# Masked cross-attention, then shared and top-two routed expert feed-forward layers

A Trainium2 kernel in Tile, and a series of changes to it. Each change is traced through the code, then its result is given.

The kernel works through 16 chunks of 512 tokens as a software pipeline: `plan` puts each call on a numbered step with `at`, six units to a chunk and two chunks to a value of `e`. TensorE forms scores in PSUM and adds the negated row maxima with a matmul against `negb`; ScalarE takes the exponentials, VectorE transposes them and TensorE multiplies by the values. Each `e` is then normalised, gated, scattered by expert pair into pages in DRAM, and passed through a shared expert by `shs`, `sha` and `shz`. `routed_all` afterwards runs the pages through weights picked by loaded expert numbers and adds the rows into `out`. Semaphores derived from the tile accesses order the engines, and each tag of a pool has a small number of slots that its tiles take in code order.

## The inputs

The reference program's inputs, by name, type and shape:

~~~text
x: float32 [128, 64, 128]
ctx_1024: float32 [128, 64, 128]
mask_BxS2_ik0: int32 [128, 64]
g_xattn: float32 [1]
g_ffn: float32 [1]
L0_xattn_WQ: float32 [128, 128]
L0_xattn_WK: float32 [128, 128]
L0_xattn_WV: float32 [128, 128]
L0_xattn_WO: float32 [128, 128]
L0_ffn_gate_w: float32 [8, 128]
L0_ffn_gate_b: float32 [8]
L0_ffn_w1: float32 [8, 128, 128]
L0_ffn_b1: float32 [8, 128]
L0_ffn_w3: float32 [8, 128, 128]
L0_ffn_b3: float32 [8, 128]
L0_ffn_w2: float32 [8, 128, 128]
L0_ffn_b2: float32 [8, 128]
L0_ffn_ws1: float32 [256, 128]
L0_ffn_bs1: float32 [256]
L0_ffn_ws3: float32 [256, 128]
L0_ffn_bs3: float32 [256]
L0_ffn_ws2: float32 [128, 256]
L0_ffn_bs2: float32 [128]
~~~

## The kernel

This version passes the check below. Parts that the changes do not touch are left out, as marked.

~~~python
import math
from contextlib import ExitStack
import numpy as np
import concourse.bass as bass
import concourse.tile as tile
from concourse import mybir
F32 = mybir.dt.float32
FR = mybir.dt.float32r
BF = mybir.dt.bfloat16
HP = mybir.dt.float16
I32 = mybir.dt.int32
AF = mybir.ActivationFunctionType
ALU = mybir.AluOpType
AX = mybir.AxisListType
PSUM = bass.MemoryType.PSUM
DRAM = bass.MemoryType.DRAM
NB, S, D = 128, 64, 128
T = NB * S
CB = 8
CT = CB * S
NCH = NB // CB
ST = 2 * CT
NPAIR = 28
ROW = 132
DUMP = 8 * 128
QSC = 16.0
BIG = 60000.0
def constants():
# ... lines 29 to 53 left out
    h2["frep"] = np.tile(np.where(k32[:, None] > k32[None, :], -BIG, 0.0), (1, CT // 32))
# ... lines 55 to 69 left out
PACKS, OFF = constants()
CENT = np.eye(128, dtype=np.float32) - np.float32(1.0 / 128.0)
OPT = {}
class K:
    def __init__(s, ctx, tc, A, nch):
        s.ctx, s.tc, s.nc, s.A, s.nch = ctx, tc, tc.nc, A, nch
        e = ctx.enter_context
        s.cp = e(tc.tile_pool(name="cp", bufs=1))
        s.dr = e(tc.tile_pool(name="dr", bufs=2, space=DRAM))
        s.steps = {}
        s.st = {c: {} for c in range(nch)}
        s.sx = {e: {} for e in range(nch // 2)}
        s.mvs, s.kins = {}, {}
    def at(s, n, f):
        s.steps.setdefault(n, []).append(f)
    def const(s, n):
        if n == "cent":
            return s.w3[:, 2]
        nm, o, w = OFF[n]
        return s.packs[nm][:, o:o + w]
    def masks(s, i):
        fr, kr = OFF["frep"], OFF["krep"]
        q = s.nc.scalar.dma_start if i == 0 else (lambda a, b: s.sync(a, b, 0))
        q(s.Kx[i][96:128].rearrange("p a b t -> p (a b) t"),
                    s.A["cm"][:, kr[1]:kr[1] + kr[2]].unsqueeze(1).to_broadcast([32, 16, CT]))
        q(s.Qs[i][96:128], s.A["cm"][:, fr[1]:fr[1] + fr[2]].unsqueeze(1).to_broadcast([32, 4, CT]))
    def setup(s):
        nc, A, cp, tp = s.nc, s.A, s.cp, s.tp
        s.Qs, s.Kx, s.Vx, s.oh = [], [], [], []
        for i in range(2):
            s.Qs.append(s.kp.tile([128, 4, CT], HP, tag=f"Qs{i}", name=f"Qs{i}"))
            s.Kx.append(s.kp.tile([128, 4, 4, CT], HP, tag=f"Kx{i}", name=f"Kx{i}"))
            s.Vx.append(s.kp.tile([128, 2 * CB, 4, 36], F32, tag=f"Vx{i}", name=f"Vx{i}"))
            s.oh.append(s.kp.tile([48, 16, 32], BF, tag=f"oh{i}", name=f"oh{i}"))
        s.packs = {}
        s.w3 = cp.tile([128, 3, 128], F32, name="w3s")
        s.packs["cf"] = cp.tile([128, PACKS["cf"].shape[1]], F32, name="cf")
        s.packs["ch"] = cp.tile([128, PACKS["ch"].shape[1]], HP, name="ch")
        s.wts = cp.tile([128, 3, 128], F32, name="wts3")
        s.wv, s.wo, s.wop = s.wts[:, 0], s.wts[:, 1], s.wts[:, 2]
        mi = tp.tile([128, 256], I32, name="mi")
        g2 = tp.tile([128, 2], F32, name="g2")
        m3 = tp.tile([48, 8, 32], I32, name="m3")
# ... lines 113 to 127 left out
        s.wqc = cp.tile([128, 128], F32, name="wqc")
        s.proj(0, "k")
        s.qkout(0, "k")
        wps = s.po.tile([128, 512], F32, tag="po", name="wps")
# ... lines 132 to 144 left out
        s.negb = cp.tile([128, 128], FR, name="negb")
        nc.vector.tensor_copy(s.negb, s.const("negi"))
        s.nm = cp.tile([128, 256], F32, name="nm")
        nc.vector.tensor_scalar(s.nm, mi, 0.0, 1.0 / (math.sqrt(8.0) * QSC * QSC), ALU.is_equal, ALU.mult)
        s.scale2(0)
        s.tg = cp.tile([128, 2], F32, name="tg")
        nc.scalar.activation(s.tg, g2, AF.Tanh)
        s.ones3 = cp.tile([3, 128], BF, name="ones3")
        nc.vector.memset(s.ones3, 1.0)
        s.mf = cp.tile([48, 8, 32], F32, name="mf")
        nc.vector.tensor_scalar(s.mf, m3, 0.0, None, ALU.not_equal)
        s.meanfix(0)
    def vinit(s, i):
        s.nc.gpsimd.memset(s.Vx[i], 0.0)
        for g in range(4):
            s.nc.gpsimd.memset(s.Vx[i][g * 32:g * 32 + 32, :, g, 32:36], 1.0)
    def setup2(s):
        nc = s.nc
        s.masks(1)
        kv = s.Kx[1].rearrange("p a b t -> p (a b t)").bitcast(F32)
        with s.tc.issue_after(s.rx0):
            nc.gpsimd.memset(kv[0:96], 0.0)
            s.vinit(1)
    def load_c(s, c, part=3):
        st = s.st[c]
        for i, (n, a) in enumerate((("cT", "ctxT"), ("xT", "xT"))):
            if part >> i & 1:
                st[n] = s.io.tile([128, CT], F32, tag=n, name=f"{n}{c}")
                s.sync(st[n], s.A[a][:, c * CT:(c + 1) * CT], c - 3)
    def sync(s, dst, src, after=None):
        k = max([a for a in s.kins if after is not None and a <= max(after, 0)], default=None)
        with (ExitStack() if k is None else s.tc.issue_after(s.kins[k])):
            return s.nc.sync.dma_start(dst, src)
    def load_x(s, e):
        st = s.sx[e]
        st["x"] = s.io.tile([128, 8, 128], F32, tag="x", name=f"x{e}", bufs=3)
        s.sync(st["x"], s.A["x"][e * ST:(e + 1) * ST, :].rearrange("(t p) d -> p t d", p=128), 2 * e - 4)
    def proj(s, c, o):
        nc, st = s.nc, s.st[c]
        n, w = ("xT", s.wqc) if o == "q" else ("cT", s.w3[:, 1])
        oh = st[o + "h"] = s.wk.tile([128, CT], HP, tag=o + "h", name=f"{o}h{c}")
        ol = st[o + "l"] = s.wk.tile([128, CT], HP, tag=o + "l", name=f"{o}l{c}")
        p = s.pp.tile([128, 512], F32, tag="pm", name=f"p{o}{c}")
        nc.tensor.matmul(p, w, st[n], start=True, stop=True)
        f = s.wk.tile([128, 512], F32, tag="pf", name=f"f{o}{c}")
        nc.scalar.activation(f, p, AF.Copy, scale=QSC)
        nc.scalar.activation(oh, p, AF.Copy, scale=QSC)
        (nc.gpsimd if c else nc.vector).tensor_tensor(ol, f, oh, ALU.subtract)
    def vproj(s, c):
        nc, st = s.nc, s.st[c]
        st["v"] = s.wk.tile([128, 4, 128], F32, tag="v", name=f"v{c}")
        p = s.pp.tile([128, 4, 128], F32, tag="pm", name=f"pv{c}")
        for j in range(4):
            nc.tensor.matmul(p[:, j], st["cT"][:, j * 128:(j + 1) * 128], s.wv, start=True, stop=True, skip_group_check=True)
        nc.scalar.copy(st["v"], p)
    def qkout(s, c, o):
        st = s.st[c]
        d = st[o + "d"] = s.dr.tile([4, 3, 32, CT], HP, tag=o + "d", name=f"{o}d{c}")
        for part, n in enumerate("hhl" if o == "q" else "hlh"):
            s.nc.sync.dma_start(d[:, part], st[o + n])
    def vout(s, c):
        st = s.st[c]
        st["vd"] = s.dr.tile([4, 128, 128], F32, tag="vd", name=f"vd{c}")
        s.nc.sync.dma_start(st["vd"].rearrange("t p c -> p t c"), st["v"])
    def kin(s, c):
        kx = s.Kx[c % 2]
        for h in range(4):
            k = s.nc.sync.dma_start(kx[h * 24:h * 24 + 24, :, h, :], s.st[c]["kd"][h].rearrange("a (d g) t -> (a d) g t", g=4))
        s.kins[c] = k.ins
    def qin(s, c):
        s.nc.sync.dma_start(s.Qs[c % 2][0:96], s.st[c]["qd"].rearrange("h a (d g) t -> (h a d) g t", g=4))
    def vin(s, c):
        for g in range(4):
            s.nc.sync.dma_start(s.Vx[c % 2][g * 32:(g + 1) * 32, :, g, 0:32],
                                s.st[c]["vd"].rearrange("t (x k) (g c) -> k (t x) g c", k=32, g=4)[:, :, g, :])
    def mv(s, i):
        if i not in s.mvs:
            s.mvs[i] = s.sm.tile([128, 2, 8, 2], F32, tag="mv", name=f"mv{i}", bufs=3)
        return s.mvs[i]
    def stats1(s, e, R):
        if OPT.get("st1act", 0) and e:
            nc, st = s.nc, s.sx[e]
            if R == 0:
                st["m1"] = s.sm.tile([128, 2, 8], F32, tag="m1", name=f"m1{e}")
            m, sl = st["m1"], slice(R * 2, R * 2 + 2)
            jk = s.sm.tile([128, 128], F32, tag="jk", name=f"jk{e}{R}", bufs=1)
            for t in range(R * 2, R * 2 + 2):
                nc.scalar.activation(jk, st["x"][:, t], AF.Copy, accum_out=m[:, 0, t:t + 1])
            nc.gpsimd.tensor_scalar(m[:, 0, sl], m[:, 0, sl], -1.0 / 128, None, ALU.mult)
            for t in range(R * 2, R * 2 + 2):
                nc.scalar.activation(jk, st["x"][:, t], AF.Square, bias=m[:, 0, t:t + 1], accum_out=m[:, 1, t:t + 1])
            nc.gpsimd.tensor_scalar(s.mv(e - 2)[:, 0, sl, 1], m[:, 1, sl], 1.0 / 128, None, ALU.mult)
            return
        s.stats(s.sx[e]["x"], s.mv(e - 2)[:, 0], R, f"a{e}")
    def stats2(s, e, R):
        s.stats(s.sx[e]["x1"], s.mv(e)[:, 1], R, f"b{e}")
    def stats(s, src, mv, R, nm):
        for j in range(R * 2, R * 2 + 2):
            bn = s.sm.tile([128, 6], F32, tag="bn" + nm[0], name=f"bn{nm}{j}")
            s.nc.vector.bn_stats(bn, src[:, j, :])
            s.nc.vector.bn_aggr(mv[:, j, :], bn)
    def rstd(s, i):
        V = s.nc.vector
        sl = slice(0 if i + 2 < s.nch // 2 else 1, 2 if i >= 0 else 1)
        n = sl.stop - sl.start
        v = s.mv(i)[:, sl, :, 1]
        tl = lambda t, dt=F32: s.sm.tile([128, 2, 8], dt, tag="rs" + t, name=f"rs{t}{i}")[:, sl]
        h, gi, y, a = tl("h"), tl("g", I32), tl("y"), tl("a")
        V.tensor_scalar(h, v, 1e-5, 0.5, ALU.add, ALU.mult)
        V.tensor_scalar(gi, h.bitcast(I32), 1, None, ALU.arith_shift_right)
        V.tensor_scalar(y.bitcast(I32), gi, -1.0, float(0x5F3759DF - 0x400000 - 2**31), ALU.mult, ALU.add)
        for _ in range(3):
            V.tensor_tensor(a, y, y, ALU.mult)
            V.tensor_tensor(a, a, h, ALU.mult)
            V.scalar_tensor_tensor(y, a, 1.5, y, ALU.subtract, ALU.mult)
        if sl.start == 0:
            s.sx[i + 2]["r1"] = y[:, 0]
        if sl.stop == 2:
            s.sx[i]["r2"] = y[:, n - 1]
    def scale(s, e):
        nc, st = s.nc, s.sx[e]
        st["rx"] = s.sm.tile([128, 8, 4], F32, tag="rx", name=f"rx{e}")
        i = nc.gpsimd.tensor_tensor(st["rx"], st["r1"].unsqueeze(2).to_broadcast([128, 8, 4]),
                                s.const("rexp").unsqueeze(1).to_broadcast([128, 8, 4]), ALU.mult)
        if e == 0:
            s.rx0 = i.ins
    def scale2(s, e):
        nc, st = s.nc, s.sx[e]
        p = s.pp.tile([128, 512], F32, tag="pm", name=f"psc{e}")
        nc.tensor.matmul(p[:, :32], s.const("rsel"), st["rx"].rearrange("p a b -> p (a b)"), start=True, stop=True)
        st["sc"] = s.sm.tile([128, 32], F32, tag="sc", name=f"sc{e}")
        nc.vector.tensor_tensor(st["sc"], p[:, :32], s.nm[:, e * 32:(e + 1) * 32], ALU.mult)
    def meanfix(s, c):
        nc, st, sx = s.nc, s.st[c], s.sx[c // 2]
        cs = s.sm.tile([128, 16], F32, tag="cs", name=f"cs{c}")
        (nc.gpsimd if OPT.get("mfp", 0) else nc.vector).tensor_reduce(cs, st["cT"].rearrange("p (a k) -> p a k", k=32), AX.X, ALU.add)
        if c % 2 == 0:
            sx["cd"] = s.sm.tile([128, 16], F32, tag="cd", name=f"cd{c}")
        cv = cs.rearrange("p (b h) -> p b h", h=2)
        nc.gpsimd.tensor_tensor(sx["cd"][:, (c % 2) * 8:(c % 2) * 8 + 8], cv[:, :, 1], cv[:, :, 0], ALU.subtract)
    def meanfix2(s, e):
        nc, st = s.nc, s.sx[e]
        p = s.pp.tile([128, 512], F32, tag="pm", name=f"pmf{e}")
        nc.tensor.matmul(p[:, :16], s.wv, st["cd"], start=True, stop=True)
        st["vm"] = s.sm.tile([128, 3, 16], F32, tag="vm", name=f"vm{e}")
        nc.scalar.activation(st["vm"], p[:, :16].unsqueeze(1).to_broadcast([128, 3, 16]), AF.Copy, scale=1.0 / 64.0)
    def meanfix3(s, e):
        nc, st = s.nc, s.sx[e]
        p2 = s.pp.tile([128, 512], F32, tag="pm", name=f"pmg{e}")
        nc.tensor.matmul(p2[:48, :128], st["vm"].rearrange("p a b -> p (a b)"), s.wo, start=True, stop=True)
        tl = lambda t, dt: s.sm.tile([48, 128], dt, tag=t, name=f"{t}{e}", bufs=1)
# ... lines 296 to 302 left out
        st["w3"] = s.sm.tile([48, 128], BF, tag="w3", name=f"w3{e}")
        nc.gpsimd.tensor_scalar(w, h2, pc[:48, 1:2], None, ALU.mult)
        nc.gpsimd.tensor_tensor(st["w3"], w, t1, ALU.subtract)
    def onehot(s, e):
        s.nc.gpsimd.tensor_tensor(s.oh[e % 2],
                                  s.const("osel")[:48].unsqueeze(2).to_broadcast([48, 16, 32]),
                                  s.mf[:, e, :].unsqueeze(1).to_broadcast([48, 16, 32]), ALU.mult)
    def unit(s, n):
        return n // 6, (n // 3) % 2, n % 3
    def S_(s, n):
# ... lines 313 to 316 left out
        p = s.ps.tile([128, 512], F32, tag="S", name=f"S{n}")
        if u == 0:
# ... lines 319 to 324 left out
            nc.tensor.matmul(p, s.const("fdiag"), s.const("irep"), start=False, stop=False, skip_group_check=True)
        else:
            for bb in range(2):
                t = (Q * 4 + (u - 1) * 2 + bb) * 64
                for g in range(4):
                    nc.tensor.matmul(p[g * 32:g * 32 + 32, bb * 256:bb * 256 + 256], qs[:, g, t + 32:t + 64],
                                     kx[:, g, :, t:t + 64], start=(bb == 0), stop=False, skip_group_check=True,
                                     tile_position=(0, g * 32))
        h = 16 if u == 0 else 8
        mx = s.sm.tile([128, 16], FR, tag="mx", name=f"mx{n}", bufs=4)
        nc.vector.tensor_reduce(mx[:, :h], p.rearrange("p (h k) -> p h k", h=h), AX.X, ALU.max)
        st["S", Q, u] = p, mx
    def X_(s, n):
# ... lines 338 to 340 left out
        p, mx = st["S", Q, u]
        h = 16 if u == 0 else 8
        nc.tensor.matmul(p, s.negb, mx[:, :h].unsqueeze(2).to_broadcast([128, h, 512 // h]), start=False, stop=True, skip_group_check=True)
        if u < 2:
            for n in ("E", "T"):
                st[n, Q, u] = s.wk.tile([128, 4, 4, 32 + 32 * u], F32, tag=f"{n}{u}", name=f"{n}{u}{c}_{Q}")
        E = st["E", Q, min(u, 1)]
        for b in (range(4) if u == 0 else range(2 * u - 2, 2 * u)):
            k = (((c % 2) * 2 + Q) * 2 + (u > 0)) * 4 + b
            sc = s.sx[c // 2]["sc"][:, k:k + 1]
            src = p[:, b * 128:(b + 1) * 128] if u == 0 else p[:, (b % 2) * 256:(b % 2 + 1) * 256]
            nc.scalar.activation(E[:, b], src.rearrange("p (h k) -> p h k", h=4), AF.Exp, scale=sc)
    def T_(s, c, Q, u):
        st = s.st[c]
        f = lambda n: st[n, Q, min(u, 1)].rearrange("p a b c -> p (a b c)")[:, max(u - 1, 0) * 512:max(u - 1, 0) * 512 + 512]
        s.nc.vector.transpose(f("T"), f("E"))
    def AV(s, c, Q, hf):
        nc, st = s.nc, s.st[c]
        vx, ET = s.Vx[c % 2], st["T", Q, hf]
        if hf == 0:
            st["a", Q] = s.pa.tile([128, 2, 4, 36], F32, tag="A", name=f"A{c}_{Q}")
        a = st["a", Q]
        for h in range(4):
            for kb in range(hf + 1):
                for b in range(4):
                    v = vx[:, (Q * 4 + b) * 2 + kb].rearrange("p g c -> p (g c)")[:, h::4]
                    nc.tensor.matmul(a[b * 32:b * 32 + 32, hf, h], ET[:, b, h, kb * 32:kb * 32 + 32], v,
                                     start=(hf == 0 and h == 0), stop=(hf == 1 and kb == 1 and h == 3),
                                     skip_group_check=True, tile_position=(0, b * 32))
    def N_(s, e, R):
        nc, sx = s.nc, s.sx[e]
        a = s.st[e * 2 + R // 2]["a", R % 2].rearrange("p t h (g c) -> p (t h g) c", c=9)
        r = s.sm.tile([128, 32], F32, tag="rc", name=f"rc{e}_{R}")
        nc.vector.reciprocal(r, a[:, :, 8])
        sx["An", R] = s.wk.tile([128, 2, 128], F32, tag="An", name=f"An{e}_{R}")
        nc.vector.tensor_tensor(sx["An", R].rearrange("p t (w c) -> p (t w) c", c=8), a[:, :, 0:8],
                                r.unsqueeze(2).to_broadcast([128, 32, 8]), ALU.mult)
    def Y_(s, e, R):
        nc, sx = s.nc, s.sx[e]
        p = sx["po", R] = s.po.tile([128, 4, 128], F32, tag="po", name=f"po{e}_{R}")
        for j in range(2):
            nc.tensor.transpose(p[:, j], sx["An", R][:, j], s.const("ident"))
        sx["AT", R] = s.wk.tile([128, 2, 128], F32, tag="AT", name=f"AT{e}_{R}")
        nc.scalar.copy(sx["AT", R], p[:, 0:2])
    def W_(s, e, R):
        nc, st = s.nc, s.sx[e]
        p = st["po", R]
        for j in range(2):
            nc.tensor.matmul(p[:, 2 + j], st["AT", R][:, j], s.wop, start=(j == 0), stop=(j == 1), skip_group_check=True)
        nc.tensor.matmul(p[:, 2], s.oh[e % 2][:, R * 4:R * 4 + 4].rearrange("p b q -> p (b q)"), st["w3"], start=False, stop=True, skip_group_check=True)
        if R == 0:
            st["x1"] = s.wk.tile([128, 8, 128], F32, tag="x1", name=f"x1{e}", bufs=2)
        sl = slice(R * 2, R * 2 + 2)
        nc.vector.scalar_tensor_tensor(st["x1"][:, sl], p[:, 2:4], s.tg[:, 0:1], st["x"][:, sl], ALU.mult, ALU.add)
    def norm2(s, e):
        nc, st = s.nc, s.sx[e]
        r = st["r2"]
        nb = s.sm.tile([128, 8], F32, tag="nb", name=f"nb{e}")
        nc.vector.scalar_tensor_tensor(nb, s.mv(e)[:, 1, :, 0], -1.0, r, ALU.mult, ALU.mult)
        nc.vector.tensor_scalar(nb, nb, 1.0, None, ALU.add)
        st["rw"] = s.wk.tile([128, 8, ROW], F32, tag="rw", name=f"rw{e}", bufs=3)
        for t in range(8):
            nc.scalar.activation(st["rw"][:, t, 0:128], st["x1"][:, t], AF.Identity, bias=nb[:, t:t + 1], scale=r[:, t:t + 1])
    def xpose(s, e, hf):
        nc, st = s.nc, s.sx[e]
        if hf == 0:
            st["xf"] = s.wk.tile([128, ST], F32, tag="xf", name=f"xf{e}")
        p = s.po.tile([128, 4, 128], F32, tag="po", name=f"pt{e}{hf}")
        for j in range(4):
            nc.tensor.transpose(p[:, j], st["rw"][:, hf * 4 + j, 0:128], s.const("ident"))
        nc.scalar.copy(st["xf"][:, hf * 512:hf * 512 + 512], p.rearrange("p a b -> p (a b)"))
    def logits(s, G, e):
        nc, st = s.nc, s.sx[e]
        i = G.index(e)
        p = s.po.tile([128, 512], F32, tag="po", name=f"pg{e}")
        for t in range(8):
            nc.tensor.matmul(p[:, t * 8:t * 8 + 8], st["xf"][:, t * 128:(t + 1) * 128], s.gw, start=True, stop=True, skip_group_check=True)
        if i == 0:
            s.sx[G[0]]["l"] = s.sm.tile([128, 64 * len(G)], F32, tag="gl", name=f"gl{e}", bufs=2)
        nc.scalar.copy(s.sx[G[0]]["l"][:, i * 64:i * 64 + 64], p[:, :64])
    def gate(s, G):
        e = G[0]
        nc, st = s.nc, s.sx[e]
        V = nc.vector
        nt = 8 * len(G)
        tl = lambda n, w=8 * nt, dt=F32: s.sm.tile([128, w], dt, tag="g" + n, name=f"g{n}{e}", bufs=1)
        v8 = lambda t: t.rearrange("p (t e) -> p t e", e=8)
        b8 = lambda t: t.unsqueeze(2).to_broadcast([128, nt, 8])
        l = st["l"]
        eq, oh1, l2, oh2, dx = tl("eq"), tl("o1"), tl("l2"), tl("o2"), tl("dx", 9 * nt)
# ... lines 431 to 455 left out
        for i, q in enumerate(G):
            rw, f = s.sx[q]["rw"], slice(i * 8, i * 8 + 8)
            V.tensor_tensor(rw[:, :, 128], z[:, f], sw[:, f], ALU.add)
            V.tensor_tensor(rw[:, :, 129], w2[:, f], sw[:, f], ALU.subtract)
            nc.gpsimd.tensor_copy(rw[:, :, 130].bitcast(I32), s.packs["ci"][:, q * 8:q * 8 + 8])
            nc.gpsimd.memset(rw[:, :, 131], 0.0)
        ph = s.sm.tile([128, nt, NPAIR], HP, tag="ph", name=f"ph{e}")
# ... lines 463 to 469 left out
    def route(s, G):
        e, nt = G[0], 8 * len(G)
        nc, st = s.nc, s.sx[e]
        V = nc.vector
        R = s.rt
        ph = st["ph"]
        p = s.po.tile([128, nt + 1, NPAIR], F32, tag="po", name=f"pp{e}")
# ... lines 477 to 481 left out
        pr = s.sm.tile([128, nt + 1, NPAIR], F32, tag="rp", name=f"rp{e}", bufs=1)
        nc.scalar.copy(pr, p)
        p = pr
        tl = lambda n, w=NPAIR, dt=F32: s.sm.tile([128, w], dt, tag="r" + n, name=f"r{n}{e}", bufs=1)
        cn, ov, ni, n = tl("cn"), tl("ov"), tl("ni", dt=I32), tl("n")
        cmc, dab, bc, np_, en = tl("cmc"), tl("dab"), tl("bc"), tl("np"), tl("en")
        V.tensor_tensor(cmc, R["cap"], R["c"], ALU.subtract)
        V.tensor_tensor(cn, R["c"], p[:, nt], ALU.add)
# ... lines 490 to 495 left out
        for k in (1, 2, 4, 8, 16):
            V.tensor_tensor(sb[:, 16:], sa[:, 16:], sa[:, 16 - k:16 - k + NPAIR], ALU.add)
            sa, sb = sb, sa
        V.scalar_tensor_tensor(np_, sa[:, 16:], R["na"], n, ALU.add, ALU.subtract)
        bb = tl("bb")
        V.scalar_tensor_tensor(bb, np_, 128.0, R["cap"], ALU.mult, ALU.subtract)
        V.tensor_tensor(dab, R["A"], bb, ALU.subtract)
        V.tensor_tensor(bc, bb, R["c"], ALU.add)
        b8 = lambda t: t.unsqueeze(1).to_broadcast([128, nt, NPAIR])
        ad = s.sm.tile([128, nt, NPAIR], F32, tag="rad", name=f"rad{e}", bufs=1)
        lt = s.sm.tile([128, nt, NPAIR], F32, tag="rlt", name=f"rlt{e}", bufs=1)
# ... lines 507 to 510 left out
        nc.gpsimd.tensor_tensor(ad, ad, ph, ALU.mult)
        sl = tl("sl", nt)
        V.tensor_reduce(sl, ad, AX.X, ALU.add)
        st["slot"] = s.sm.tile([128, nt], I32, tag="slot", name=f"slot{e}")
        V.tensor_copy(st["slot"], sl)
        V.scalar_tensor_tensor(en, n, 0.0, dab, ALU.is_gt, ALU.mult)
        V.tensor_tensor(R["A"], R["A"], en, ALU.subtract)
        V.tensor_tensor(en, np_, n, ALU.add)
        ge = tl("ge")
        V.tensor_scalar(ge, np_, s.const("iota"), None, ALU.is_le)
        V.scalar_tensor_tensor(ge, en, s.const("iota"), ge, ALU.is_gt, ALU.mult)
        V.tensor_tensor(R["own"], R["own"], ge, ALU.add)
        V.tensor_copy(R["c"], cn)
        V.scalar_tensor_tensor(R["cap"], n, 128.0, R["cap"], ALU.mult, ALU.add)
        V.tensor_tensor(R["na"], R["na"], sa[:, 16 + NPAIR - 1:16 + NPAIR], ALU.add)
    def scatter(s, G, e):
        nc, st = s.nc, s.sx[e]
        o = G.index(e) * 8
        slot = s.sx[G[0]]["slot"]
        for t in range(8):
            i = nc.gpsimd.indirect_dma_start(out=s.xb[:, :], out_offset=bass.IndirectOffsetOnAxis(ap=slot[:, o + t:o + t + 1], axis=0),
                                             in_=st["rw"][:, t], in_offset=None)
            s.tc.declare_no_dep(i.ins, group="rows", reason="every token has a slot of its own")
            s.tc.add_to_no_dep_group("rows", i.ins)
    def setup3(s):
        nc, A, cp = s.nc, s.A, s.cp
        s.packs["ci"] = cp.tile([128, 72], I32, name="ci")
        s.sync(s.packs["ci"], A["ci"], 0)
        gw = s.tp.tile([128, 8], F32, name="gwr")
        gb = s.tp.tile([1, 8], F32, name="gbr")
        s.sync(gw, A["gwT"], 0)
        s.sync(gb, A["gate_b"].rearrange("(o n) -> o n", o=1), 0)
        p = s.pp.tile([128, 512], F32, tag="pm", name="pgw")
        nc.tensor.matmul(p[:, :8], s.const("cent"), gw, start=True, stop=False)
        nc.tensor.matmul(p[:, :8], s.const("inv")[0:1], gb, start=False, stop=True)
        s.gw = cp.tile([128, 8], F32, name="gw")
        nc.scalar.copy(s.gw, p[:, :8])
        s.rt = {k: cp.tile([128, w], F32, tag="rt" + k, name="rt" + k)
                for k, w in (("c", NPAIR), ("cap", NPAIR), ("A", NPAIR), ("own", NPAIR), ("na", 1), ("sa", 16 + NPAIR), ("sb", 16 + NPAIR))}
        for t in s.rt.values():
            nc.gpsimd.memset(t, 0.0)
        pad = s.wk.tile([128, 8, ROW], F32, tag="rw", name="pad", bufs=3)
        nc.gpsimd.memset(pad, 0.0)
        nc.gpsimd.tensor_copy(pad[:, :, 130].bitcast(I32), s.packs["ci"][:, 64:72])
        s.NP = (s.nch * CT + NPAIR * 127) // 128
        s.xb = s.dr.tile([s.NP * 128, ROW], F32, name="xb", bufs=1)
        s.pad = pad
    def prefill(s, i):
        if i < s.NP:
            n = min(8, s.NP - i)
            s.sync(s.xb[i * 128:(i + n) * 128].rearrange("(j p) w -> p j w", p=128), s.pad[:, :n], 1 + i // 40)
        else:
            s.sync(s.A["out"][T:T + DUMP].rearrange("(j p) w -> p j w", p=128), s.pad[:, :, 0:128], 2)
    def shared_w(s):
        nc, A, cp = s.nc, s.A, s.cp
        wr = s.wk.tile([128, 512], F32, tag="pf", name="swr")
        br = s.wk.tile([1, 512], F32, tag="sbr", name="sbr", bufs=1)
        b2 = s.sm.tile([48, 128], F32, tag="w", name="sb2f", bufs=1)[0:3]
        s.sw2 = cp.tile([128, 2, 128], F32, name="sw2")
# ... lines 570 to 573 left out
        p = s.pp.tile([128, 512], F32, tag="pm", name="psw")
        nc.tensor.matmul(p, s.const("cent"), wr, start=True, stop=False)
        nc.tensor.matmul(p, s.const("inv")[0:1], br, start=False, stop=True)
        s.swh = cp.tile([128, 512], FR, name="swh")
        s.swl = cp.tile([128, 512], FR, name="swl")
        for m in range(2):
            w = slice(m * 256, m * 256 + 256)
            nc.scalar.activation(s.swh[:, w], p[:, w], AF.Copy, scale=1.0 - 0.5 * m)
            nc.vector.scalar_tensor_tensor(s.swl[:, w], p[:, w], 1.0 - 0.5 * m, s.swh[:, w].bitcast(F32), ALU.mult, ALU.subtract)
        s.sb3 = cp.tile([3, 128], BF, name="sb3")
        h1, t1, h2 = [s.sm.tile([48, 128], d, tag=t, name=f"sb{t}", bufs=1)[0:3] for t, d in (("h1", BF), ("t1", F32), ("h2", BF))]
        pc = s.const("pc3")[0:3]
        nc.vector.tensor_copy(h1, b2)
        nc.vector.scalar_tensor_tensor(t1, h1, pc[:, 0:1], b2, ALU.mult, ALU.subtract)
        nc.vector.tensor_copy(h2, t1)
        nc.vector.scalar_tensor_tensor(s.sb3, h2, pc[:, 1:2], t1, ALU.mult, ALU.subtract)
    def shs(s, e, hf):
        nc, st = s.nc, s.sx[e]
        xs = st["xf"][:, hf * 512:hf * 512 + 512]
        h = st["sh", hf] = s.wk.tile([128, 512], FR, tag="sh", name=f"sh{e}{hf}")
        l = st["sl", hf] = s.wk.tile([128, 512], FR, tag="sl", name=f"sl{e}{hf}")
        nc.scalar.copy(h, xs)
        nc.gpsimd.tensor_tensor(l, xs, h.bitcast(F32), ALU.subtract)
    def sha(s, e, hf, f):
        nc, st = s.nc, s.sx[e]
        h, l = st["sh", hf], st["sl", hf]
        pp = []
        for m in range(2):
            w = slice(m * 256 + f * 128, m * 256 + f * 128 + 128)
            p = s.po.tile([128, 512], F32, tag="po", name=f"sa{e}{hf}{f}{m}")
            nc.tensor.matmul(p, s.swh[:, w], h, start=True, stop=False)
# ... lines 605 to 607 left out
        a = s.wk.tile([128, 512], F32, tag="sg", name=f"sg{e}{hf}{f}")
        nc.scalar.activation(a, pp[0], AF.Tanh, scale=0.5)
        g = st["hh", hf, f] = s.wk.tile([128, 512], F32, tag=f"hh{f}", name=f"shh{e}{hf}{f}", bufs=1)
# ... lines 611 to 613 left out
    def shz(s, e, hf):
        nc, st = s.nc, s.sx[e]
        z = s.po.tile([128, 4, 128], F32, tag="po", name=f"sz{e}{hf}")
        for t in range(4):
            for f in range(2):
                nc.tensor.matmul(z[:, t], st["hh", hf, f][:, t * 128:(t + 1) * 128], s.sw2[:, f], start=(t == 0 and f == 0), stop=False, skip_group_check=True)
        nc.tensor.matmul(z, s.ones3, s.sb3.unsqueeze(1).to_broadcast([3, 4, 128]), start=False, stop=True, skip_group_check=True)
        sl = slice(hf * 4, hf * 4 + 4)
        x1 = st["x1"][:, sl]
        nc.vector.scalar_tensor_tensor(x1, z, s.tg[:, 1:2], x1, ALU.mult, ALU.add)
        c = e * 2 + hf
        nc.sync.dma_start(s.A["out"][c * CT:(c + 1) * CT].rearrange("(t p) d -> p t d", p=128), x1)
    def routed_all(s):
        nc, A, tc = s.nc, s.A, s.tc
        E = mybir.EngineType
        with ExitStack() as x:
            cp = x.enter_context(tc.tile_pool(name="rcp", bufs=1, reuse_waits="tile"))
            wk = x.enter_context(tc.tile_pool(name="rwk", bufs=3, reuse_waits="tile"))
            px = x.enter_context(tc.tile_pool(name="rpx", bufs=2, space=PSUM, reuse_waits="tile"))
            ident = s.const("ident")
            wr = cp.tile([128, 2048], F32, name="rwr")
            br = cp.tile([1, 2048], F32, name="rbr")
            wh = cp.tile([128, 2048], FR, name="rwh")
            wl = cp.tile([128, 2048], FR, name="rwl")
            w2 = cp.tile([128, 1024], F32, name="rw2")
            b2 = cp.tile([128, 1024], F32, name="rb2")
# ... lines 640 to 643 left out
            for j in range(4):
                w = slice(j * 512, j * 512 + 512)
                p = px.tile([128, 512], F32, tag="a", name=f"prw{j}")
                nc.tensor.matmul(p, s.const("cent"), wr[:, w], start=True, stop=False)
# ... lines 648 to 650 left out
            ep = cp.tile([128, 2], F32, name="rep")
            tmp = cp.tile([128, NPAIR], F32, name="rtmp")
            for j, n in enumerate(("elo", "ehi")):
                nc.vector.tensor_tensor(tmp, s.rt["own"], s.const(n), ALU.mult)
                nc.vector.tensor_reduce(ep[:, j:j + 1], tmp, AX.X, ALU.add)
            p = px.tile([128, 512], F32, tag="x", name="pep", bufs=1)
            for j in range(2):
                nc.tensor.transpose(p[0:1, j * 128:(j + 1) * 128], ep[:, j:j + 1], ident)
            et = cp.tile([1, 128, 2], I32, name="ret")
            nc.vector.tensor_copy(et.rearrange("p i j -> p j i"), p[0:1, :256].rearrange("p (j i) -> p j i", j=2))
            adds = []
            for g in range(0, s.NP, 4):
                n = min(4, s.NP - g)
                pg = wk.tile([128, 4, ROW], F32, tag="pg", name=f"pg{g}")
                nc.sync.dma_start(pg[:, :n], s.xb[g * 128:(g + n) * 128].rearrange("(j p) w -> p j w", p=128))
                _, ee = nc.values_load_multi_w_load_instructions(
                    et[0:1, g:g + n].rearrange("p i j -> p (i j)"), engines=(E.PE, E.DVE), min_val=0, max_val=7,
                    skip_runtime_bounds_check_because="an expert's number, one of eight by construction")
                p = px.tile([128, 4, 128], F32, tag="x", name=f"px{g}", bufs=1)
                for i in range(n):
                    nc.tensor.transpose(p[:, i], pg[:, i, 0:128], ident)
                xh = wk.tile([128, 4, 128], FR, tag="xh", name=f"xh{g}")
                xl = wk.tile([128, 4, 128], FR, tag="xl", name=f"xl{g}")
                nc.scalar.copy(xh[:, :n], p[:, :n])
                nc.vector.tensor_tensor(xl[:, :n], p[:, :n], xh[:, :n].bitcast(F32), ALU.subtract)
                for i in range(n):
                    r, q = pg[:, i], g + i
                    a = px.tile([128, 2, 2, 128], F32, tag="a", name=f"pa{q}")
                    for j in range(2):
                        w = bass.ds(ee[i * 2 + j] * 256, 256)
                        for k, (u, v) in enumerate(((xh, wh), (xl, wh), (xh, wl))):
                            nc.tensor.matmul(a[:, j], u[:, i], v[:, w], start=(k == 0 and j == 0), stop=(k == 2), skip_group_check=True)
                    sg = wk.tile([128, 2, 128], F32, tag="sg", name=f"sg{q}")
                    nc.scalar.activation(sg, a[:, :, 0], AF.Silu)
                    h = wk.tile([128, 2, 128], F32, tag="h", name=f"h{q}")
                    for j in range(2):
                        nc.vector.scalar_tensor_tensor(h[:, j], a[:, j, 1], r[:, 128 + j:129 + j], sg[:, j], ALU.mult, ALU.mult)
                    ht = px.tile([128, 2, 128], F32, tag="ht", name=f"pht{q}")
                    for j in range(2):
                        nc.tensor.transpose(ht[:, j], h[:, j], ident)
                    hs = wk.tile([128, 2, 128], F32, tag="hs", name=f"hs{q}")
                    nc.scalar.copy(hs, ht)
                    y = px.tile([128, 128], F32, tag="y", name=f"py{q}")
                    for j in range(2):
                        nc.tensor.matmul(y, hs[:, j], w2[:, bass.ds(ee[i * 2 + j] * 128, 128)], start=(j == 0), stop=(j == 1))
                    o1 = wk.tile([128, 128], F32, tag="o1", name=f"o1{q}")
                    o2 = wk.tile([128, 128], F32, tag="o2", name=f"o2{q}", bufs=8)
                    nc.vector.scalar_tensor_tensor(o1, b2[:, bass.ds(ee[i * 2] * 128, 128)], r[:, 128:129], y, ALU.mult, ALU.add)
                    nc.vector.scalar_tensor_tensor(o2, b2[:, bass.ds(ee[i * 2 + 1] * 128, 128)], r[:, 129:130], o1, ALU.mult, ALU.add)
                    ins = nc.gpsimd.indirect_dma_start(out=A["out"][:, :], out_offset=bass.IndirectOffsetOnAxis(ap=r[:, 130:131].bitcast(I32), axis=0),
                                                       in_=o2, in_offset=None, compute_op=ALU.add)
                    for z in adds[-7:]:
                        tc.declare_no_dep(ins.ins, z, reason="rows of different tokens")
                    adds.append(ins.ins)
    def plan(s):
        L = lambda f, *a: (lambda: f(*a))
        N = s.nch * 6
        NE = s.nch // 2
        at = s.at
        P = dict(T=2, AV=3, N=3, Y=4, W=5, st=5, rs=6, n2=6, xp=8, lg=9, ga=10, ro=13, sc=15, sh=9, shd=6, f1=3, z=5,
                 S2=-8, S3=4, pf=6, sw=8, x1=-2, lx=22, s1=18, scl=6, oh=2, mf=1,
                 lc=18, pk=12, pq=11, ko=11, qo=10, vp=9, vo=8, mn=8, ki=7, qi=7, vi=4)
        P.update({k: v for k, v in OPT.items() if k in P})
        for n in range(N):
            c, Q, u = s.unit(n)
# ... lines 716 to 718 left out
            if u != 1:
                at(n + P["AV"], L(s.AV, c, Q, u // 2))
            if u == 2:
                e, R = c // 2, (c % 2) * 2 + Q
# ... lines 723 to 725 left out
                at(n + P["st"], L(s.stats2, e, R))
        for e in range(NE):
            b = e * 12 + 11
            at(b + P["rs"], L(s.rstd, e))
            at(b + P["n2"], L(s.norm2, e))
            at(b + P["xp"], L(s.xpose, e, 0))
            at(b + P["xp"], L(s.xpose, e, 1))
            G = [e & ~1, e | 1] if (e | 1) < NE - 2 else [e]
            at(b + P["lg"], L(s.logits, G, e))
            if e == G[-1]:
                at(b + P["ga"], L(s.gate, G))
                at(b + P["ro"], L(s.route, G))
                for q in G:
                    at(b + P["sc"], L(s.scatter, G, q))
            for hf in range(2):
                v = b + P["sh"] + P["shd"] * hf
                at(v, L(s.shs, e, hf))
                at(v + 1, L(s.sha, e, hf, 0))
                at(v + P["f1"], L(s.sha, e, hf, 1))
                at(v + P["z"], L(s.shz, e, hf))
            v = e * 12
            if e:
                at(max(v - P["lx"], P["x1"]), L(s.load_x, e))
                for R in range(4):
                    at(max(v - P["s1"] + R, P["x1"] + 2 + R), L(s.stats1, e, R))
                at(v - P["scl"], L(s.scale, e))
                at(v - P["scl"] + 2, L(s.scale2, e))
                at(v - P["oh"], L(s.onehot, e))
            at(v + P["mf"], L(s.meanfix2, e))
            at(v + P["mf"] + 1, L(s.meanfix3, e))
        if NE > 1:
            at(P["x1"] + 6, L(s.rstd, -1))
        for c in range(1, s.nch):
            v = c * 6
# ... lines 760 to 772 left out
        NP = (s.nch * CT + NPAIR * 127) // 128
        for k, i in enumerate([*range(0, NP, 8), NP]):
            at(P["pf"] + k, L(s.prefill, i))
        at(P["sw"], L(s.shared_w))
    def run(s):
        with ExitStack() as x:
            e = x.enter_context
            s.ps = e(s.tc.tile_pool(name="ps", bufs=OPT.get("ps", 3), space=PSUM))
            s.pa = e(s.tc.tile_pool(name="pa", bufs=1, space=PSUM))
            s.pp = e(s.tc.tile_pool(name="pp", bufs=1, space=PSUM))
            s.po = e(s.tc.tile_pool(name="po", bufs=OPT.get("po", 3), space=PSUM))
            s.kp = e(s.tc.tile_pool(name="kp", bufs=1))
            s.io = e(s.tc.tile_pool(name="io", bufs=2))
            s.wk = e(s.tc.tile_pool(name="wk", bufs=2))
            s.sm = e(s.tc.tile_pool(name="sm", bufs=2))
            with s.tc.tile_pool(name="tp", bufs=1) as s.tp:
# ... lines 789 to 795 left out
def body(nc, tc, nch=NCH, **A):
    with ExitStack() as ctx:
        K(ctx, tc, A, nch).run()
def layout(i):
    g = {n[7:] if n.startswith("L0_ffn_") else n: np.asarray(v) for n, v in i.items()}
    WQ, WK, WV, WO = [g["L0_xattn_" + n] for n in ("WQ", "WK", "WV", "WO")]
    x, c, m = g["x"].reshape(T, D), g["ctx_1024"].reshape(T, D), g["mask_BxS2_ik0"]
    a = dict(x=x.reshape(32, 4, 2, 32, D).transpose(0, 2, 1, 3, 4).reshape(T, D), xT=x.T, ctxT=c.T, mask=m, maskT=np.tile(m.reshape(8, 4, 4, 2, 32).transpose(4, 0, 1, 3, 2).reshape(32, 256), (4, 1)), mask3=np.tile(m.reshape(8, 16, 64)[:, :, :32].transpose(1, 0, 2), (3, 1, 1)),
             g2=np.tile(np.concatenate([g["g_xattn"], g["g_ffn"]])[None, :], (128, 1)))
# ... lines 805 to 818 left out
def unlay(o):
    return o[:T].reshape(32, 2, 4, 32, D).transpose(0, 2, 1, 3, 4).reshape(NB, S, D)
def kernel(**inputs):
# ... lines 822 to 825 left out
    for n, v in layout(inputs).items():
        arrays[f"in_{n}_dram"] = v
        aps[n] = nc.dram_tensor(f"in_{n}_dram", v.shape, mybir.dt.from_np(v.dtype), kind="ExternalInput").ap()
    aps["out"] = nc.dram_tensor("out_0_dram", (T + DUMP, D), F32, kind="ExternalOutput").ap()
# ... lines 830 to 834 left out
~~~

## The check

Each version is built for the chip and then run in the instruction-level simulator with its race detector on. The run must end, and the outputs must be finite and agree with the reference within bounds. A version can fail by a data race (a PSUM bank conflict among them), a semaphore race, a deadlock, NaN or inf, wrong values, a read of memory that it has not written, or a refusal by the build. The simulator fills memory that was never written with NaN and refuses most reads of bytes that still belong to an earlier tile. Tile gives a tile its slot at its first write; tiles of one tag take their slots in the order in which the code first writes them, while other ready work may be reordered; a deadlock over slots is found when the kernel is built.

## Change 1, to the kernel above

~~~diff
--- before.py
+++ after.py
@@ -587,6 +587,17 @@
         nc.vector.scalar_tensor_tensor(t1, h1, pc[:, 0:1], b2, ALU.mult, ALU.subtract)
         nc.vector.tensor_copy(h2, t1)
         nc.vector.scalar_tensor_tensor(s.sb3, h2, pc[:, 1:2], t1, ALU.mult, ALU.subtract)
+    def park(s, e):
+        st = s.sx[e]
+        for n in ("xf", "x1"):
+            st[n + "d"] = s.dr.tile([128, ST], F32, name=f"{n}d{e}", bufs=1)
+            s.nc.sync.dma_start(st[n + "d"], st[n] if n == "xf" else st[n].rearrange("p a b -> p (a b)"))
+    def unpark(s, e):
+        st = s.sx[e]
+        st["xf"] = s.wk.tile([128, ST], F32, tag="xf", name=f"xg{e}")
+        st["x1"] = s.wk.tile([128, 8, 128], F32, tag="x1", name=f"xh{e}", bufs=2)
+        for n in ("xf", "x1"):
+            s.nc.sync.dma_start(st[n] if n == "xf" else st[n].rearrange("p a b -> p (a b)"), st[n + "d"])
     def shs(s, e, hf):
         nc, st = s.nc, s.sx[e]
         xs = st["xf"][:, hf * 512:hf * 512 + 512]
@@ -707,7 +718,7 @@
         N = s.nch * 6
         NE = s.nch // 2
         at = s.at
-        P = dict(T=2, AV=3, N=3, Y=4, W=5, st=5, rs=6, n2=6, xp=8, lg=9, ga=10, ro=13, sc=15, sh=9, shd=6, f1=3, z=5,
+        P = dict(T=2, AV=3, N=3, Y=4, W=5, st=5, rs=6, n2=6, xp=8, lg=9, ga=10, ro=13, sc=15, sh=9, shd=6, df=2, dd=5, dl=3, f1=3, z=5,
                  S2=-8, S3=4, pf=6, sw=8, x1=-2, lx=22, s1=18, scl=6, oh=2, mf=1,
                  lc=18, pk=12, pq=11, ko=11, qo=10, vp=9, vo=8, mn=8, ki=7, qi=7, vi=4)
         P.update({k: v for k, v in OPT.items() if k in P})
@@ -737,8 +748,14 @@
                 at(b + P["ro"], L(s.route, G))
                 for q in G:
                     at(b + P["sc"], L(s.scatter, G, q))
+            late = NE - 1 - e if e < NE - 1 and e >= NE - 1 - OPT.get("ndef", 3) else 0
+            w = b + P["sh"]
+            if late:
+                at(b + P["xp"], L(s.park, e))
+                w = NE * 12 - 1 + P["df"] + late * P["dd"]
+                at(w - P["dl"], L(s.unpark, e))
             for hf in range(2):
-                v = b + P["sh"] + P["shd"] * hf
+                v = w + P["shd"] * hf
                 at(v, L(s.shs, e, hf))
                 at(v + 1, L(s.sha, e, hf, 0))
                 at(v + P["f1"], L(s.sha, e, hf, 1))
~~~

The change parks `xf` and `x1` of up to three late values of `e` in DRAM, reloads them whole through the same tags, and moves their `shs`, `sha` and `shz` steps later. Two things are to be checked: whether each `xf` and `x1` reload gets a slot without waiting on a later `sh` tile, and whether each `hh{f}` tile can be released while interleaved `sha` calls hold `po` tiles.

`late` is 1, 2, 3 for e = 6, 5, 4, so `w` is 102, 107, 112 and `unpark` falls at 99, 104, 109; e = 7 keeps 104. Tag `xf` has two slots, claimed by `unpark(6)` at 99, `xpose` of e = 7 at 103 and `unpark(5)` at 104. The first two tiles are last read by `shs(6, 1)` at 108 and `shs(7, 1)` at 110. Tag `sh` is first written in code order, and `shs(5, 0)` at 107, which reads the third tile, stands before both.

So the reload of e = 5 waits for (6, 1) or (7, 1), these wait behind (5, 0) in tag `sh`, and (5, 0) waits for the reload. Its `x1` reload is stuck as well, behind `shz(6, 1)` and `shz(7, 1)`.

The `hh0` tile of (6, 0) is freed by `shz(6, 0)` at 107, whose one `po` tile fits beside the two of `sha(7, 0, 0)` in three slots. The slot passes to `sha(7, 0, 0)`; the claimer after that, `sha(5, 0, 0)` at 108, lacks its `sh` tile. The build deadlocks.

Verdict: it deadlocks.

Result: the version deadlocked.

~~~text
DeadlockException: Deadlock detected!
Tile xh5_6966 (needed by I-6968, InstDMACopy from kernel.py::600) is waiting for a slot of tag 'x1' of pool 'wk' (bufs=2); all of that tag's slots are held by x17_6448, xh6_6893.
Tile xg5_6965 (needed by I-6967, InstDMACopy from kernel.py::600) is waiting for a slot of tag 'xf' of pool 'wk' (bufs=2); all of that tag's slots are held by xf7_6952, xg6_6892.
If the tiles on a line above must be live at the same time, raise bufs= for their tag or give some of them another tag.
  line 847, in kernel: with tile.TileContext(nc, schedule_with_timeline_sim=True) as tc:
~~~

## Change 2, to the kernel above

This one passes the check and is taken as given; some later changes start from it.

~~~diff
--- before.py
+++ after.py
@@ -587,9 +587,19 @@
         nc.vector.scalar_tensor_tensor(t1, h1, pc[:, 0:1], b2, ALU.mult, ALU.subtract)
         nc.vector.tensor_copy(h2, t1)
         nc.vector.scalar_tensor_tensor(s.sb3, h2, pc[:, 1:2], t1, ALU.mult, ALU.subtract)
+    def park(s, e):
+        st = s.sx[e]
+        for n in ("xf", "x1"):
+            st[n + "d"] = s.dr.tile([128, ST], F32, name=f"{n}d{e}", bufs=1)
+            s.nc.sync.dma_start(st[n + "d"], st[n] if n == "xf" else st[n].rearrange("p a b -> p (a b)"))
+    def unpark(s, e, hf):
+        st, w = s.sx[e], slice(hf * 512, hf * 512 + 512)
+        for n, t in (("xf", "xT"), ("x1", "cT")):
+            st[n, hf] = s.io.tile([128, CT], F32, tag=t, name=f"{n}l{e}{hf}")
+            s.nc.sync.dma_start(st[n, hf], st[n + "d"][:, w])
     def shs(s, e, hf):
         nc, st = s.nc, s.sx[e]
-        xs = st["xf"][:, hf * 512:hf * 512 + 512]
+        xs = st["xf", hf] if ("xf", hf) in st else st["xf"][:, hf * 512:hf * 512 + 512]
         h = st["sh", hf] = s.wk.tile([128, 512], FR, tag="sh", name=f"sh{e}{hf}")
         l = st["sl", hf] = s.wk.tile([128, 512], FR, tag="sl", name=f"sl{e}{hf}")
         nc.scalar.copy(h, xs)
~~~

## Change 3, to the kernel above

This one passes the check and is taken as given; a later change starts from it.

~~~diff
--- before.py
+++ after.py
@@ -587,6 +587,17 @@
         nc.vector.scalar_tensor_tensor(t1, h1, pc[:, 0:1], b2, ALU.mult, ALU.subtract)
         nc.vector.tensor_copy(h2, t1)
         nc.vector.scalar_tensor_tensor(s.sb3, h2, pc[:, 1:2], t1, ALU.mult, ALU.subtract)
+    def park(s, e):
+        st = s.sx[e]
+        for n in ("xf", "x1"):
+            st[n + "d"] = s.dr.tile([128, ST], F32, name=f"{n}d{e}", bufs=1)
+            s.nc.sync.dma_start(st[n + "d"], st[n] if n == "xf" else st[n].rearrange("p a b -> p (a b)"))
+    def unpark(s, e):
+        st = s.sx[e]
+        st["xf"] = s.wk.tile([128, ST], F32, tag="xf", name=f"xg{e}")
+        st["x1"] = s.wk.tile([128, 8, 128], F32, tag="x1", name=f"xh{e}", bufs=2)
+        for n in ("xf", "x1"):
+            s.nc.sync.dma_start(st[n] if n == "xf" else st[n].rearrange("p a b -> p (a b)"), st[n + "d"])
     def shs(s, e, hf):
         nc, st = s.nc, s.sx[e]
         xs = st["xf"][:, hf * 512:hf * 512 + 512]
~~~

## Change 4, on top of change 2

~~~diff
--- before.py
+++ after.py
@@ -629,7 +629,7 @@
                 nc.tensor.matmul(z[:, t], st["hh", hf, f][:, t * 128:(t + 1) * 128], s.sw2[:, f], start=(t == 0 and f == 0), stop=False, skip_group_check=True)
         nc.tensor.matmul(z, s.ones3, s.sb3.unsqueeze(1).to_broadcast([3, 4, 128]), start=False, stop=True, skip_group_check=True)
         sl = slice(hf * 4, hf * 4 + 4)
-        x1 = st["x1"][:, sl]
+        x1 = st["x1", hf].rearrange("p (a b) -> p a b", b=128) if ("x1", hf) in st else st["x1"][:, sl]
         nc.vector.scalar_tensor_tensor(x1, z, s.tg[:, 1:2], x1, ALU.mult, ALU.add)
         c = e * 2 + hf
         nc.sync.dma_start(s.A["out"][c * CT:(c + 1) * CT].rearrange("(t p) d -> p t d", p=128), x1)
@@ -717,7 +717,7 @@
         N = s.nch * 6
         NE = s.nch // 2
         at = s.at
-        P = dict(T=2, AV=3, N=3, Y=4, W=5, st=5, rs=6, n2=6, xp=8, lg=9, ga=10, ro=13, sc=15, sh=9, shd=6, f1=3, z=5,
+        P = dict(T=2, AV=3, N=3, Y=4, W=5, st=5, rs=6, n2=6, xp=8, lg=9, ga=10, ro=13, sc=15, sh=9, shd=6, df=2, dd=6, dl=4, trs=0, tn2=0, txp=0, tlg=2, tga=4, tro=8, tsc=12, f1=3, z=5,
                  S2=-8, S3=4, pf=6, sw=8, x1=-2, lx=22, s1=18, scl=6, oh=2, mf=1,
                  lc=18, pk=12, pq=11, ko=11, qo=10, vp=9, vo=8, mn=8, ki=7, qi=7, vi=4)
         P.update({k: v for k, v in OPT.items() if k in P})
@@ -736,19 +736,27 @@
                 at(n + P["st"], L(s.stats2, e, R))
         for e in range(NE):
             b = e * 12 + 11
-            at(b + P["rs"], L(s.rstd, e))
-            at(b + P["n2"], L(s.norm2, e))
-            at(b + P["xp"], L(s.xpose, e, 0))
-            at(b + P["xp"], L(s.xpose, e, 1))
+            lag = (lambda k: P[k]) if e < NE - 1 else (lambda k: P[k] + P["t" + k])
+            at(b + lag("rs"), L(s.rstd, e))
+            at(b + lag("n2"), L(s.norm2, e))
+            at(b + lag("xp"), L(s.xpose, e, 0))
+            at(b + lag("xp"), L(s.xpose, e, 1))
             G = [e & ~1, e | 1] if (e | 1) < NE - 2 else [e]
-            at(b + P["lg"], L(s.logits, G, e))
+            at(b + lag("lg"), L(s.logits, G, e))
             if e == G[-1]:
-                at(b + P["ga"], L(s.gate, G))
-                at(b + P["ro"], L(s.route, G))
+                at(b + lag("ga"), L(s.gate, G))
+                at(b + lag("ro"), L(s.route, G))
                 for q in G:
-                    at(b + P["sc"], L(s.scatter, G, q))
+                    at(b + lag("sc"), L(s.scatter, G, q))
+            lo = NE - 1 - OPT.get("ndef", 3)
             for hf in range(2):
                 v = b + P["sh"] + P["shd"] * hf
+                if e >= lo:
+                    v = NE * 12 - 1 + P["df"] + ((e - lo) * 2 + hf) * P["dd"]
+                    if e < NE - 1:
+                        if hf == 0:
+                            at(b + P["xp"], L(s.park, e))
+                        at(v - P["dl"], L(s.unpark, e, hf))
                 at(v, L(s.shs, e, hf))
                 at(v + 1, L(s.sha, e, hf, 0))
                 at(v + P["f1"], L(s.sha, e, hf, 1))
~~~

The change parks `xf` and `x1` of three late values of `e`, reloads halves through `xT` and `cT`, spaces the last four's shared work after the main steps, and delays the last `logits`-to-`scatter` chain. Two things are to be checked: whether `hh{f}` and `po` slots free in the order the spaced `sha` and `shz` calls claim them, and whether `shz` reads the half that `unpark` loaded.

With `lo` = 4, the eight pairs (e, hf) get `v` = 97, 103, up to 139. Each runs `shs` at v, `sha` at v + 1 and v + 3, and `shz` at v + 5. An `hh{f}` tile is last read at v + 5, and its single slot is next claimed at v + 7 or later. `po` has three slots: a `sha` takes two, a `shz` one. The tiles of e = 7 from `xpose` (103), `logits` (106) and `route` (116) are copied out inside their own calls. No claim waits on a later call.

`park` stores `x1` as "p a b -> p (a b)", so columns hf*512 to hf*512 + 511 are rows hf*4 to hf*4 + 3, which is `sl`. `unpark` loads that slice, and `shz` views it as [128, 4, 128], the shape of `z`. `unpark` claims its `cT` slot at v - 4; for e = 5 and 6 the tile two claims back ends with `shz` at v - 7, and for e = 4 it is the `cT` of chunk 14 or 15, loaded for the main steps. The `x1` tile of e = 4 is free after `park` at 67, before `stats2(6, 0)` at 79 reads the one for e = 6. All orders hold.

Verdict: it passes the check.

Result: the version passed the check.

## Change 5, on top of change 4

~~~diff
--- before.py
+++ after.py
@@ -629,7 +629,7 @@
                 nc.tensor.matmul(z[:, t], st["hh", hf, f][:, t * 128:(t + 1) * 128], s.sw2[:, f], start=(t == 0 and f == 0), stop=False, skip_group_check=True)
         nc.tensor.matmul(z, s.ones3, s.sb3.unsqueeze(1).to_broadcast([3, 4, 128]), start=False, stop=True, skip_group_check=True)
         sl = slice(hf * 4, hf * 4 + 4)
-        x1 = st["x1", hf].rearrange("p (a b) -> p a b", b=128) if ("x1", hf) in st else st["x1"][:, sl]
+        x1 = st["x1"][:, sl]
         nc.vector.scalar_tensor_tensor(x1, z, s.tg[:, 1:2], x1, ALU.mult, ALU.add)
         c = e * 2 + hf
         nc.sync.dma_start(s.A["out"][c * CT:(c + 1) * CT].rearrange("(t p) d -> p t d", p=128), x1)
~~~

The change makes `shz` always take `x1` from `st["x1"][:, sl]`, while `park`, `unpark` and the postponed steps stay as they are. Two things are to be checked: whether the two `x1` slots free early enough for the `W_` calls that come before the postponed `shz`, and whether the `cT` tiles that `unpark` fills can be released in time for the next ones.

Tag `x1` has two slots. `shz` now reads `st["x1"][:, sl]`, so the tile of e = 4 lasts until `shz(4, 1)` at 108 and that of e = 5 until `shz(5, 1)` at 120. `stats2(6, 0)` stands at 74 + 5 = 79 and reads the `x1` tile that `W_(6, 0)` makes, so that third tile is claimed while both slots are taken.

`W_(6, 0)` must write it to finish with the `po` tile of `Y_(6, 0)`. `W_(6, 1)` and `W_(6, 2)` write the same slotless tile, so their `po` tiles stay too: three held of three. `route` at 84 and `sha(4, 0, 0)` at 98 claim `po` after these. Hence e = 6 waits for `shz(4, 1)`, which needs `sha` and `po`, and `po` waits for `W_(6, 0)`, which waits for its `x1` slot. The circle is closed.

The `cT` tiles that `unpark` fills have the load as their only access, so each is free when its load has landed. That place holds; the `x1` circle deadlocks the build.

Verdict: it deadlocks.

Result: the version deadlocked.

~~~text
DeadlockException: Deadlock detected!
Tile x16_5650 (needed by I-5651, InstTensorScalarPtr from kernel.py::394) is waiting for a slot of tag 'x1' of pool 'wk' (bufs=2); all of that tag's slots are held by x14_3963, x15_4931.
Tile sh50_7054 (needed by I-7056, InstTensorCopy from kernel.py::605) is waiting for a slot of tag 'sh' of pool 'wk' (bufs=2); all of that tag's slots are held by sh40_6831, sh41_6982.
Tile pp4_6024 (needed by I-6025, InstMatmult from kernel.py::478) is waiting for a slot of tag 'po' of pool 'po' (bufs=3); all of that tag's slots are held by po6_0_5591, po6_1_5782, po6_2_5978.
Tile An7_1_6527 (needed by I-6528, InstTensorTensor from kernel.py::376) is waiting for a slot of tag 'An' of pool 'wk' (bufs=2); all of that tag's slots are held by An6_3_6158, An7_0_6352.
[cut]
~~~

## Change 6, on top of change 3

~~~diff
--- before.py
+++ after.py
@@ -718,7 +718,7 @@
         N = s.nch * 6
         NE = s.nch // 2
         at = s.at
-        P = dict(T=2, AV=3, N=3, Y=4, W=5, st=5, rs=6, n2=6, xp=8, lg=9, ga=10, ro=13, sc=15, sh=9, shd=6, f1=3, z=5,
+        P = dict(T=2, AV=3, N=3, Y=4, W=5, st=5, rs=6, n2=6, xp=8, lg=9, ga=10, ro=13, sc=15, sh=9, shd=6, df=2, dd=6, dl=4, trs=0, tn2=0, txp=0, tlg=2, tga=4, tro=8, tsc=12, f1=3, z=5,
                  S2=-8, S3=4, pf=6, sw=8, x1=-2, lx=22, s1=18, scl=6, oh=2, mf=1,
                  lc=18, pk=12, pq=11, ko=11, qo=10, vp=9, vo=8, mn=8, ki=7, qi=7, vi=4)
         P.update({k: v for k, v in OPT.items() if k in P})
@@ -748,8 +748,14 @@
                 at(b + P["ro"], L(s.route, G))
                 for q in G:
                     at(b + P["sc"], L(s.scatter, G, q))
+            late = NE - 1 - e if e < NE - 1 and e >= NE - 1 - OPT.get("ndef", 3) else 0
+            w = b + P["sh"]
+            if late:
+                at(b + P["xp"], L(s.park, e))
+                w = NE * 12 - 1 + P["df"] + late * P["dd"]
+                at(w - P["dl"], L(s.unpark, e))
             for hf in range(2):
-                v = b + P["sh"] + P["shd"] * hf
+                v = w + P["shd"] * hf
                 at(v, L(s.shs, e, hf))
                 at(v + 1, L(s.sha, e, hf, 0))
                 at(v + P["f1"], L(s.sha, e, hf, 1))
~~~

The change schedules `park` and `unpark` for up to three late values of `e`, moves their `shs`, `sha` and `shz` steps later, and adds entries to `P`. Two things are to be checked: whether `sha` and `shz` of different `e` claim `po` and `hh{f}` slots in an order that can complete, and whether each `xf` reload gets a slot before the `sh` tile that reads it is due.

`w` is 103, 109, 115 for e = 6, 5, 4; e = 7 keeps 104. `po` tiles are first written by `sha(5, 0, 0)` and `sha(6, 1, 0)` at 110, `sha(7, 1, 0)` at 111, then `sha(5, 0, 1)` and `sha(6, 1, 1)` at 112. `sha(7, 1, 0)` reads a third `sh` tile, while the two slots of `sh` belong to (5, 0) and (6, 1), read until 112. That is a circle, but it starts only once `shs(5, 0)` has run.

Tag `xf` has two slots, claimed by `unpark(6)` at 99, `xpose` of e = 7 at 103 and `unpark(5)` at 105. The first tile is last read by `shs(6, 1)`, at 109 but appended after `shs(5, 0)`; the second by `shs(7, 1)` at 110. `shs(5, 0)` reads the third, and tag `sh` is first written in code order.

So the reload of e = 5 waits for (6, 1) or (7, 1), both wait behind (5, 0), and (5, 0) waits for the reload. Its `x1` reload sits behind `shz(6, 1)` and `shz(7, 1)`. `shs(5, 0)` never runs, so this circle is met first.

Verdict: it deadlocks.

Result: the version deadlocked.

~~~text
DeadlockException: Deadlock detected!
Tile xh5_6981 (needed by I-6983, InstDMACopy from kernel.py::600) is waiting for a slot of tag 'x1' of pool 'wk' (bufs=2); all of that tag's slots are held by x17_6448, xh6_6893.
Tile xg5_6980 (needed by I-6982, InstDMACopy from kernel.py::600) is waiting for a slot of tag 'xf' of pool 'wk' (bufs=2); all of that tag's slots are held by xf7_6938, xg6_6892.
Tile pg12_7917 (needed by I-7918, InstDMACopy from kernel.py::676) is waiting for a slot of tag 'pg' of pool 'rwk' (bufs=3); all of that tag's slots are held by pg0_7506, pg4_7643, pg8_7780.
If the tiles on a line above must be live at the same time, raise bufs= for their tag or give some of them another tag.
  line 847, in kernel: with tile.TileContext(nc, schedule_with_timeline_sim=True) as tc:
~~~

## Change 7, on top of change 2

~~~diff
--- before.py
+++ after.py
@@ -629,7 +629,7 @@
                 nc.tensor.matmul(z[:, t], st["hh", hf, f][:, t * 128:(t + 1) * 128], s.sw2[:, f], start=(t == 0 and f == 0), stop=False, skip_group_check=True)
         nc.tensor.matmul(z, s.ones3, s.sb3.unsqueeze(1).to_broadcast([3, 4, 128]), start=False, stop=True, skip_group_check=True)
         sl = slice(hf * 4, hf * 4 + 4)
-        x1 = st["x1"][:, sl]
+        x1 = st["x1", hf].rearrange("p (a b) -> p a b", b=128) if ("x1", hf) in st else st["x1"][:, sl]
         nc.vector.scalar_tensor_tensor(x1, z, s.tg[:, 1:2], x1, ALU.mult, ALU.add)
         c = e * 2 + hf
         nc.sync.dma_start(s.A["out"][c * CT:(c + 1) * CT].rearrange("(t p) d -> p t d", p=128), x1)
@@ -717,7 +717,7 @@
         N = s.nch * 6
         NE = s.nch // 2
         at = s.at
-        P = dict(T=2, AV=3, N=3, Y=4, W=5, st=5, rs=6, n2=6, xp=8, lg=9, ga=10, ro=13, sc=15, sh=9, shd=6, f1=3, z=5,
+        P = dict(T=2, AV=3, N=3, Y=4, W=5, st=5, rs=6, n2=6, xp=8, lg=9, ga=10, ro=13, sc=15, sh=9, shd=6, df=2, dd=6, dl=4, trs=0, tn2=0, txp=0, tlg=2, tga=4, tro=8, tsc=12, f1=3, z=5,
                  S2=-8, S3=4, pf=6, sw=8, x1=-2, lx=22, s1=18, scl=6, oh=2, mf=1,
                  lc=18, pk=12, pq=11, ko=11, qo=10, vp=9, vo=8, mn=8, ki=7, qi=7, vi=4)
         P.update({k: v for k, v in OPT.items() if k in P})
@@ -747,8 +747,15 @@
                 at(b + P["ro"], L(s.route, G))
                 for q in G:
                     at(b + P["sc"], L(s.scatter, G, q))
+            late = NE - 1 - e if e < NE - 1 and e >= NE - 1 - OPT.get("ndef", 3) else 0
+            w = b + P["sh"]
+            if late:
+                at(b + P["xp"], L(s.park, e))
+                w = NE * 12 - 1 + P["df"] + late * P["dd"]
+                for hf in range(2):
+                    at(w + P["shd"] * hf - P["dl"], L(s.unpark, e, hf))
             for hf in range(2):
-                v = b + P["sh"] + P["shd"] * hf
+                v = w + P["shd"] * hf
                 at(v, L(s.shs, e, hf))
                 at(v + 1, L(s.sha, e, hf, 0))
                 at(v + P["f1"], L(s.sha, e, hf, 1))
~~~

The change schedules `park` and half-wise `unpark` for up to three late values of `e`, postpones their `shs`, `sha` and `shz`, and lets `shz` use the reloaded `x1` half. Two things are to be checked: whether `unpark` claims `xT` and `cT` slots in an order their readers can free, and whether `sha` calls of different `e` claim `hh{f}` and `po` slots in an order that can complete.

`w` is 103, 109, 115 for e = 6, 5, 4. `unpark` runs (6, 0) at 99, (5, 0) and (6, 1) at 105, (4, 0) and (5, 1) at 111, (4, 1) at 117. `shs` reads the `xT` tiles in that order, from 103 to 121, and `shz` the `cT` tiles, from 108 to 126. The `cT` claim of (4, 0) waits for `shz(5, 0)` or `shz(6, 1)` at 114, which read nothing of (4, 0). These claims close no circle themselves.

Tag `sh` has two slots. `shs(5, 0)` and `shs(6, 1)` at 109 take them, and `shs(7, 1)` at 110 needs one back. Their last readers are `sha(5, 0, 1)` and `sha(6, 1, 1)` at 112. `po` tiles are first written in code order, and `sha(7, 1, 0)` at 111 comes before both; its `nc.tensor.matmul(p, s.swh[:, w], h, start=True, stop=False)` reads the `sh` tile of (7, 1).

So `shs(7, 1)` waits for 112, 112 waits behind 111 in `po`, and 111 waits for `shs(7, 1)`. `hh0` stays with (5, 0), since `shz(5, 0)` lacks `sha(5, 0, 1)`. The build deadlocks.

Verdict: it deadlocks.

Result: the version deadlocked.

~~~text
DeadlockException: Deadlock detected!
Tile sh71_7219 (needed by I-7221, InstTensorCopy from kernel.py::605) is waiting for a slot of tag 'sh' of pool 'wk' (bufs=2); all of that tag's slots are held by sh50_7147, sh61_7151.
Tile xfl41_7359 (needed by I-7360, InstDMACopy from kernel.py::599) is waiting for a slot of tag 'xT' of pool 'io' (bufs=2); all of that tag's slots are held by xfl40_7223, xfl51_7227.
Tile x1l40_7225 (needed by I-7226, InstDMACopy from kernel.py::599) is waiting for a slot of tag 'cT' of pool 'io' (bufs=2); all of that tag's slots are held by x1l50_6982, x1l61_6986.
Tile shh610_7191 (needed by I-7193, InstTensorCopy from kernel.py::622) is waiting for a slot of tag 'hh0' of pool 'wk' (bufs=1); all of that tag's slots are held by shh500_7177.
[cut]
~~~
